# A change to a kernel

A Trainium2 kernel in raw Bass. Each change is traced through the code before it is run; then its result is given, and at the end why.

## The inputs

From the reference program:

~~~python
kernel_name = 'mk_seq_postln_d1_jaxref_r8_6c5482'
~~~

The reference program's inputs, by name, type and shape:

~~~text
L0_attn_x: float32 [32, 256, 128]
L0_attn_W_attn: float32 [384, 128]
L0_attn_W_proj: float32 [128, 128]
L0_attn_lora_attn_A: float32 [128, 64]
L0_attn_lora_attn_B: float32 [64, 384]
L0_attn_lora_proj_A: float32 [128, 64]
L0_attn_lora_proj_B: float32 [64, 128]
L0_attn_bn_gamma: float32 [384]
L0_attn_bn_beta: float32 [384]
L0_ffn_router_ln_scale: float32 [128]
L0_ffn_router_ln_bias: float32 [128]
L0_ffn_router_w: float32 [8, 128]
L0_ffn_router_b: float32 [8]
L0_ffn_expert_ln_scale: float32 [8, 128]
L0_ffn_expert_ln_bias: float32 [8, 128]
L0_ffn_w1: float32 [8, 512, 128]
L0_ffn_b1: float32 [8, 512]
L0_ffn_w2: float32 [8, 128, 512]
L0_ffn_b2: float32 [8, 128]
~~~

## The kernel

This version passes the check below. Parts that the changes do not touch are left out, as marked.

~~~python
import math
from contextlib import ExitStack
import concourse.bass as bass
from concourse import mybir
F32 = mybir.dt.float32
BF16 = mybir.dt.bfloat16
F16 = mybir.dt.float16
I32 = mybir.dt.int32
U32 = mybir.dt.uint32
ALU = mybir.AluOpType
ACT = mybir.ActivationFunctionType
AXX = mybir.AxisListType.X
P = 128
# ... lines 14 to 16 left out
EPS_FFN = 1e-6
class Progress:
    def __init__(self, eng, sem):
        self.eng, self.sem, self.base, self.n = eng, sem, 0, 0
    def did(self, ins):
        ins.then_inc(self.sem, 1)
        self.n += 1
    def settle(self, at=None):
        self.eng.wait_ge(self.sem, self.base + (self.n if at is None else at))
def wait(eng, sem, value):
    if isinstance(value, int) and value <= 0:
        return
    eng.wait_ge(sem, value)
def run_steps(eng, step, total, unroll, front, back, progress=None, per_loop=0):
# ... lines 31 to 33 left out
    if loops:
# ... lines 35 to 41 left out
                assert progress.n - start == per_loop, (progress.n - start, per_loop)
        if progress:
# ... lines 44 to 54 stand in the diff
    TPB = T // P
    CAP = NTOK + P
# ... lines 57 to 60 left out
    NPART = E + 1
# ... lines 62 to 64 left out
    DATA, FIRST, TOK, MEAN, ROOT, ROOT0 = E, E + P, E + P + 1, E + P + 2, E + P + 3, E + P + 4
    XW = ROOT0 + 1
    VW = E + P
# ... lines 68 to 70 left out
    with ExitStack() as ctx:
        def sb(name, shape, dt=F32):
            return ctx.enter_context(nc.sbuf_tensor(name, shape, dt))
        def sem(name):
            return ctx.enter_context(nc.semaphore(name))
        bank = [ctx.enter_context(nc.psum_tensor(f"bank{i}", [P, 512], F32)) for i in range(8)]
        xT = sb("xT", [P, NTOK])
        x_all = sb("x_all", [P, NT, XW])
        w1T = sb("w1T", [P, E, H])
        w2T = sb("w2T", [P, E, HC, P])
# ... lines 81 to 83 left out
        def carver(region):
            used = [0]
            def carve(shape):
                n, at = 1, used[0]
# ... lines 88 to 96 left out
        ident = sb("ident", [P, P])
        ident_b = sb("ident_b", [P, P], BF16)
        mask_b = sb("mask_b", [P, 2 * P], BF16)
        before = sb("before", [P, P], F16)
        not_before = sb("not_before", [P, P], F16)
        ones_h = sb("ones_h", [P, P], F16)
        ones = sb("ones", [P, P])
        ones_b = sb("ones_b", [P, P], BF16)
        zeros = sb("zeros", [P, P])
        inv_c = sb("inv_c", [1, P])
# ... lines 107 to 131 stand in the diff
        scr3 = sb("scr3", [P, 3, P])
        bn = sb("bn", [P, 5, 3])
# ... lines 134 to 136 left out
        s_cov, s_proj, s_var, s_rstd, s_qk, s_m, s_vw, s_mt, s_cv = [sem(n) for n in (
            "s_cov", "s_proj", "s_var", "s_rstd", "s_qk", "s_m", "s_vw", "s_mt", "s_cv")]
        wpmT = sb("wpmT", [P, P])
        wp2 = sb("wp2", [P, P])
# ... lines 141 to 144 left out
        wvvT = sb("wvvT", [P, E + VW])
        cv = sb("cv", [P, VW])
        cv3 = sb("cv3", [P, TPB * (E + VW)], BF16)
# ... lines 148 to 172 stand in the diff
        nmax, rsum = sb("nmax", [P, 2, TPB]), sb("rsum", [P, U, TPB])
        rinv = sb("rinv", [P, 2, TPB])
# ... lines 175 to 187 left out
        (s_z, s_v, s_zs, s_vs, s_sc, s_mx, s_p, s_pt, s_pts, s_y, s_oh, s_rk, s_pos, s_mv6, s_ln, s_rr, s_ge,
         s_yr) = [sem(n) for n in (
            "s_z", "s_v", "s_zs", "s_vs", "s_sc", "s_mx", "s_p", "s_pt", "s_pts", "s_y", "s_oh", "s_rk",
            "s_pos", "s_mv6", "s_ln", "s_rr", "s_ge", "s_yr")]
        s_scat = [sem(f"s_scat{i}") for i in range(ROWS)]
        n0_h = sb("n0_h", [P, E], F16)
        n0 = sb("n0", [P, E])
        base = sb("base", [P, 2, NPART])
# ... lines 196 to 221 left out
        LATE_GE = 2
        s_padd = [sem("s_padd0"), sem("s_padd1")]
        XR, YR = 4, 16
# ... lines 225 to 244 left out
        s_comb, s_mv, s_pw, s_sh, s_os, s_out = [sem(n) for n in ("s_comb", "s_mv", "s_pw", "s_sh", "s_os", "s_out")]
        s_scaled, s_first = sem("s_scaled"), sem("s_first")
        s_yb = [sem(f"s_yb{i}") for i in range(U)]
        s_own_dve, s_own_pool = sem("s_own_dve"), sem("s_own_pool")
        def own_wait(eng, s_own):
            eng.sem_inc(s_own, 1)
        out_v = out.rearrange("b (j p) c -> b p j c", p=P)
        y_v = ybuf[0:2 * NTOK, :].rearrange("(b t p k) c -> b p t (k c)", t=TPB, p=P, k=2)
        zero_col = sb("zero_col", [P, 1])
        def x_row(b, t):
            return x_all[:, b * TPB + t, DATA:DATA + P]
        def x_cols(b, t, first, end):
            return x_all[:, b * TPB + t, first:end]
        def of_batch(b):
            return slice(b * TPB, (b + 1) * TPB)
# ... lines 260 to 275 stand in the diff
                sp.dma_start(queue[DUMMY:DUMMY + E * P, :].rearrange("(a p) c -> p a c", p=P),
                             pad_rows[:, g * E:(g + 1) * E, :]).then_inc(s_zero, 16)
            def pad(g, e):
                end = sp.value_load(ends_i[0:1, g, e:e + 1], min_val=e * CAP, max_val=e * CAP + NTOK)
                sp.dma_start(queues[g][bass.ds(end, P), :], pad_rows[:, g * E + e, :]).then_inc(s_padd[g], 16)
            def group_ready(g, n_batch):
                for q in range(ROWS):
                    sp.wait_ge(s_scat[q], SCAT * len(range(q, n_batch, ROWS)))
                sp.wait_ge(s_padd[g], 16 * E)
            def load_rows(j, slot, queue):
                wait(sp, s_gt, j - XR + 1)
                wait(sp, s_ix, j - XR + 1)
                row = sp.value_load(tab_row[0:1, bass.ds(j, 1)], min_val=0, max_val=DUMMY + (E - 1) * P)
                sp.dma_start(xg[:, slot], queue[bass.ds(row, P), :]).then_inc(s_xg[slot], 16)
            sp.wait_ge(s_pad, 1)
            sp.wait_ge(s_pad2, 1)
# ... lines 292 to 294 left out
            sp.wait_ge(s_tab, 1)
            sp.wait_ge(s_sc, NB)
# ... lines 297 to 310 left out
            def results_written(n_tiles):
                for q in range(YR):
                    sp.wait_ge(s_yo[q], 16 * len(range(q, n_tiles, YR)))
            group_ready(1, NB)
            sp.wait_ge(s_tab, 2)
# ... lines 316 to 335 left out
                store(n)
            sp.wait_ge(s_out, 16 * NB)
# ... lines 338 to 343 stand in the diff
            pg.did(pool.memset(ones_h[:], 1.0))
# ... lines 345 to 352 stand in the diff
            pg.did(pool.iota(iota_e[:], [[1, E]], base=0, channel_multiplier=0, allow_small_or_imprecise_dtypes=True))
            pg.did(pool.iota(g_iota[:], [[1, NPART]], base=1, channel_multiplier=0,
                             allow_small_or_imprecise_dtypes=True))
            for g in range(2):
                pg.did(pool.iota(look[:, g, 1, 0:E], [[1, E]], base=0, channel_multiplier=0,
# ... lines 358 to 372 left out
            pg.did(pool.affine_select(out=ident[:], in_=ones[:], pattern=[[-1, P]], compare_op=ALU.is_equal,
                                      fill=0.0, base=0, channel_multiplier=1))
            pg.did(pool.affine_select(out=ident_b[:], in_=ones_b[:], pattern=[[-1, P]], compare_op=ALU.is_equal,
# ... lines 376 to 381 stand in the diff
                                      fill=0.0, base=0, channel_multiplier=1))
            pg.settle()
            pool.sem_inc(s_const, 1)
            pg.did(pool.memset(pad_rows[:, :, 0:P], 0.0))
            pg.did(pool.memset(pad_rows[:, :, P:P + 1], -1.0))
# ... lines 387 to 390 left out
            pool.sem_inc(s_rows, 1)
# ... lines 392 to 394 left out
            pg.did(pool.iota(pad_rows[:, :, P + 1:P + 2], [[P, 2 * E], [0, 1]], base=2 * NTOK + 2 * E * P,
                             channel_multiplier=1, allow_small_or_imprecise_dtypes=True))
            pg.settle()
            pool.sem_inc(s_pad2, 1)
            def scatter(b):
                pool.wait_ge(s_pos, b + 1)
                own_wait(pool, s_own_pool)
                for t in range(TPB):
                    for c in range(2):
                        pool.indirect_dma_start(
                            out=queues[b >= NB0], out_offset=bass.IndirectOffsetOnAxis(pos_i[:, b, t, c:c + 1], 0),
                            in_=x_all[:, b * TPB + t, DATA:DATA + W], in_offset=None).then_inc(s_scat[b % ROWS], 16)
# ... lines 407 to 418 left out
            def add_scaled(n):
# ... lines 420 to 422 left out
                pool.tensor_tensor(rows, rows, yb[:, n % U, :, 0, :], ALU.add).then_inc(s_comb, 1)
            BETWEEN = 6
            for j in range(NTILE0):
# ... lines 426 to 428 left out
                if j == 24:
                    last = slice((NB - LATE_GE) * TPB, NT)
                    pool.wait_ge(s_gd, 1)
                    pool.tensor_tensor(ge[:, last], e_col[:, 0:LATE_GE * TPB], gd[:, last], ALU.pow).then_inc(s_gel, 1)
# ... lines 433 to 445 left out
            root(NB - 1)
        s_fold_pe, s_fold_dve = sem("s_fold_pe"), sem("s_fold_dve")
# ... lines 448 to 500 stand in the diff
                              stop=(r == NT - 1))
# ... lines 502 to 525 stand in the diff
            mm(tally, ones_h[:], base_h[:].rearrange("p t e -> p (t e)"), start=True, stop=False,
               skip_group_check=True)
            def rank_rest(s):
                for t in range(TPB):
# ... lines 530 to 535 stand in the diff
                wait(pe, s_vs, b)
                mm(bank[1][:, 0:TPB * (E + VW)], ones_b[:], cv3[:], start=True, stop=False)
            def start_scores(b):
                wait(pe, s_p, b - 1)
                mm(bank[2 + b % 2][:, 0:2 * P], ident_b[:], mask_b[:], start=True, stop=False)
            def make_v(b):
                for t in range(TPB):
                    last = mm(bank[1][:, t * (E + VW):(t + 1) * (E + VW)], xT[:, b * T + t * P:b * T + (t + 1) * P],
                              wvvT[:], start=False, stop=(t == TPB - 1))
                last.then_inc(s_v, 1)
            def scores(b, s):
# ... lines 547 to 549 left out
                mm(sc[:, 0:P], zT[:, s, 0:P], x0, start=False, stop=False)
                mm(sc[:, P:2 * P], zT[:, s, P:T], x1, start=False, stop=True)
                mm(sc[:, 2 * P:3 * P], zT[:, s, P:T], x0, start=True, stop=True).then_inc(s_sc, 1)
            def attend_step(k, q, use, known):
# ... lines 554 to 565 stand in the diff
                if has[-1]:
                    make_z(k + 1)
                    start_v(k + 1)
                    start_scores(k + 1)
                if has[4]:
                    b, s = k - 4, k % 2
                    pe.wait_ge(s_oh, b + 1)
                    wait(pe, s_pos, b)
# ... lines 574 to 577 left out
                    add(1, before, m_sum[:, s, 1, :], start=False, stop=False).then_inc(s_rk, 1)
                if has[-1]:
                    make_v(k + 1)
                if has[1]:
# ... lines 582 to 587 stand in the diff
                if has[-1]:
                    scores(k + 1, (q + 1) % 2)
                if has[1]:
# ... lines 591 to 593 left out
                    wait(pe, s_yr, b)
                    v0, v1 = vs[:, (q - 1) % U, 0, :], vs[:, (q - 1) % U, 1, :]
# ... lines 596 to 607 stand in the diff
                    spread_table(0)
            def spread_table(g):
                pe.wait_ge(s_tabp, g + 1)
                for kind in range(2):
                    mm(bank[6][0:1, kind * P:(kind + 1) * P], tab_p[:, g, kind:kind + 1], ident[:], start=True,
                       stop=True)
                mm(bank[6][:, 2 * P:3 * P], ones[:], tab_d[:, g, :], start=True, stop=True).then_inc(s_tabt, 1)
# ... lines 615 to 620 stand in the diff
                if known is None or known < NTILE:
                    pe.wait_ge(s_xn, k + 1)
                    wait(pe, s_gts, k - 1)
                    tr(bank[q % 2][:, 0:P], xg[:, q % XR, 0:P], ident[:]).then_inc(s_gt, 1)
                if known is None or 0 <= known - 1 < NTILE:
# ... lines 626 to 628 left out
                    wait(pe, s_hs, j - 1)
                    for h in range(HC):
                        last = mm(bank[2 + s][:, h * P:(h + 1) * P], w1c[:, (q - 1) % XR, h * P:(h + 1) * P],
                                  xgT[:, s, :], start=True, stop=True)
                    last.then_inc(s_h, 1)
                if known is None or 0 <= known - 2 < NTILE:
                    j, s = k - 2, q % 2
                    pe.wait_ge(s_hs, j + 1)
                    wait(pe, s_ys, j - 1)
                    if known == 3:
                        pe.wait_ge(s_yr, NB)
                    for h in range(HC):
                        last = mm(bank[4 + s][:, 0:P], hs[:, s, h, :],
                                  w2T[:, bass.ds(e, 1), h, :].rearrange("p a d -> p (a d)"),
                                  start=(h == 0), stop=(h == HC - 1))
                    last.then_inc(s_yy, 1)
# ... lines 645 to 655 left out
                ffn_step(k, k % (2 * XR), k // (2 * XR), k)
        @block.scalar
# ... lines 658 to 690 stand in the diff
                wait(act, s_sc, b - 1)
                cp(zT[:, b % 2, :], bank[0][:, 0:T], bias=u_z[:]).then_inc(s_zs, 1)
            def copy_v(b):
                act.wait_ge(s_v, b + 1)
                wait(act, s_y, b - U + 1)
                from_x = bank[1][:, 0:2 * (E + VW)].rearrange("p (t c) -> p t c", t=TPB)
                cp(x_all[:, of_batch(b), 0:E], from_x[:, :, 0:E])
                cp(vs[:, b % U], from_x[:, :, E:E + VW]).then_inc(s_vs, 1)
            def roots(b):
# ... lines 700 to 703 left out
                act.activation(lnv[:, s, :, 0], var, ACT.Ln, bias=eps_1[:],
                               scale=1.0 + EPS_FFN).then_inc(s_ln, 1)
                act.wait_ge(s_ln, b + 1)
                act.activation(x_all[:, of_batch(b), ROOT:ROOT0 + 1], lnv[:, s], ACT.Exp, scale=-0.5).then_inc(s_rr, 1)
            def attend_step(k, q, use, known):
# ... lines 709 to 715 stand in the diff
                    copy_v(k + 1)
                if has[1]:
                    b, s = k - 1, (k - 1) % 2
# ... lines 719 to 728 stand in the diff
                    wait(act, s_pt, b - 1)
                    wait(act, s_yr, b - U + 1)
                    act.activation(pr[:, s, 0, :], bank[2 + s][:, 0:P], ACT.Exp, bias=nmax[:, s, 0:1],
                                   accum_out=rsum[:, b % U, 0:1])
                    act.activation(pr[:, s, 1:3, :].rearrange("p t c -> p (t c)"), bank[2 + s][:, P:3 * P], ACT.Exp,
                                   bias=nmax[:, s, 1:2], accum_out=rsum[:, b % U, 1:2]).then_inc(s_p, 1)
# ... lines 735 to 742 left out
            def fetch_w1(k, q):
                e = act.value_load(tab_e[0:1, bass.ds(k, 1)], min_val=0, max_val=E - 1)
                wait(act, s_h, k - XR + 1)
                cp(w1c[:, q % XR, :], w1T[:, bass.ds(e, 1), :].rearrange("p a h -> p (a h)"),
                   bias=zero_col[:]).then_inc(s_w1s, 1)
            def ffn_step(k, q, use, known):
                if known is None or known < NTILE:
                    act.wait_ge(s_gt, k + 1)
                    wait(act, s_h, k - 1)
                    cp(xgT[:, q % 2, :], bank[q % 2][:, 0:P], bias=one_col[:]).then_inc(s_gts, 1)
# ... lines 753 to 759 left out
            def norm(n):
                act.wait_ge(s_sh, n + 1)
                for t in range(TPB):
                    row = x_all[:, n * TPB + t, DATA:DATA + P]
                    last = act.activation(row, row, ACT.Identity, bias=sh7[:, n % U, t:t + 1],
                                          scale=r7[:, n % U, t:t + 1])
                last.then_inc(s_os, 1)
            def scale_second(n):
                act.wait_ge(s_yb[n % U], (n // U) * 16 + 16)
                for t in range(TPB):
                    row = yb[:, n % U, t, 0, :]
                    last = act.activation(row, row, ACT.Identity, bias=zero_col[:],
                                          scale=gates[:, n * TPB + t, 1:2])
# ... lines 773 to 801 left out
        def _(v):
            pg = Progress(v, s_dve)
# ... lines 804 to 855 stand in the diff
                op(v.tensor_tensor_reduce(scr3[:, g, :], pj[:, g, 0:P], wn[:, g, :], 1.0, EPS_BN, ALU.mult, ALU.add,
                                          bn[:, MSQ, g:g + 1]))
            op(v.tensor_copy(bn[:, MEAN_Y, :], pj[:, :, P]))
            pg.settle()
# ... lines 860 to 867 stand in the diff
            op(v.scalar_tensor_tensor(out=s01[:], in0=bn[:, SCALE, 0:1], scalar=float(C) ** -0.5, in1=bn[:, SCALE, 1:2],
                                      op0=ALU.mult, op1=ALU.mult))
            op(v.tensor_tensor(bn[:, SQ, :], bn[:, MEAN_Y, :], bn[:, SCALE, :], ALU.mult))
# ... lines 871 to 877 left out
            v.sem_inc(s_qk, 1)
# ... lines 879 to 881 left out
            v.sem_inc(s_qk, 1)
# ... lines 883 to 886 left out
            v.sem_inc(s_mt, 1)
            v.wait_ge(s_vw, 1)
# ... lines 889 to 895 stand in the diff
                                 cvp[32 * n:32 * n + 1, n, :].unsqueeze(1).to_broadcast([1, TPB, VW])))
# ... lines 897 to 905 stand in the diff
                if known == COUNT0:
                    pg.settle()
                    with nc.allow_low_precision(reason="whole numbers up to 2 * NT"):
                        v.tensor_reduce(n0_h[:], oh_all[:, 0:NB0 * TPB].rearrange("p t k e -> p e (t k)"),
                                        AXX, ALU.add).then_inc(s_n0, 1)
                b2, s2, b3, s3, b4 = k - 2, k % 2, k - 3, (k - 3) % 2, k - 4
# ... lines 912 to 933 left out
                if has[2]:
                    v.wait_ge(s_y, b2 + 1)
                    pg.settle()
                    for t in range(TPB):
                        last = v.scalar_tensor_tensor(
# ... lines 939 to 961 left out
                if has[2]:
                    pg.settle(made_st)
                    for t in range(TPB):
                        last = v.bn_aggr(x_cols(b2, t, MEAN, MEAN + 2), st6[:, t, :])
# ... lines 966 to 981 left out
                if has[4]:
                    pg.settle(made_ohr)
                    with nc.allow_low_precision(reason="whole numbers below 2**24"):
                        v.tensor_reduce(pos_i[:, b4], ohr[:], AXX, ALU.add).then_inc(s_pos, 1)
# ... lines 986 to 989 left out
                    op(v.reciprocal(rinv[:, (k - 1) % 2, :], rsum[:, (k - 1) % U, :]))
                if has[3]:
# ... lines 992 to 999 stand in the diff
                                   ALU.logical_shift_right))
                pg.settle()
                v.sem_inc(s_pad, 1)
# ... lines 1003 to 1025 left out
            def take_table(g):
                here = slice(g * NTILE0, g * NTILE0 + N_TILES[g])
# ... lines 1028 to 1132 left out
            def combine_late(n):
                if n < NB:
                    v.wait_ge(s_yb[n % U], (n // U) * 16 + 16)
                    for ins in add_rows(n, 1):
                        last = ins
# ... lines 1138 to 1160 left out
NAMES = ("x", "W_attn", "W_proj", "lora_attn_A", "lora_attn_B", "lora_proj_A", "lora_proj_B", "bn_gamma", "bn_beta")
FFN_NAMES = ("router_ln_scale", "router_ln_bias", "router_w", "router_b", "expert_ln_scale", "expert_ln_bias",
             "w1", "b1", "w2", "b2")
def kernel(**inputs):
    import numpy as np
# ... lines 1166 to 1175 stand in the diff
    build(nc, *args, out)
    r = run_bass_kernel_spmd(nc, [arrays], core_ids=[0])
    return r.results[0]["out"]
~~~

## The check

Each version is built for the chip and then run in the instruction-level simulator with its race detector on. The run must end, and the outputs must be finite and agree with the reference within bounds. A version can fail by a data race, a semaphore race, a deadlock, NaN or inf, wrong values, a read of memory that it has not written, or a refusal by the build. The simulator fills memory that was never written with NaN and refuses most reads of bytes that still belong to an earlier tile.

## Change 1, to the kernel above

~~~diff
--- before.py
+++ after.py
@@ -44,11 +44,10 @@
             progress.base, progress.n = 0, start + loops * per_loop
     for k in range(front + loops * unroll, total):
         step(k, k % unroll, k // unroll, k)
-def build(nc, x, w_attn, w_proj, la_a, la_b, lp_a, lp_b, gamma, beta, r_ls, r_lb, r_w, r_b,
-          e_ls, e_lb, w1, b1, w2, b2, out):
+def build(nc, x, x_t, wide, low, r_b, w1_t, b1_rows, w2_t, b2, out):
     NB, T, C = x.shape
-    E, H, _ = w1.shape
-    R = la_a.shape[1]
+    _, E, H = w1_t.shape
+    R = low.shape[0]
     HC = H // P
     NTOK = NB * T
     NT = NTOK // P
@@ -107,25 +106,31 @@
         iota_e = sb("iota_e", [P, E])
         part = sb("part", [P, 1])
         one_col = sb("one_col", [P, 1])
-        s_const = sem("s_const")
-        s_mat, s_par, s_go = sem("s_mat"), sem("s_par"), sem("s_go")
-        N_MAT, N_PARAM = 6, 6
+        N_SMALL, N_WARM = 3, 7
+        s_const, s_b1f, s_wr = sem("s_const"), sem("s_b1f"), sem("s_wr")
+        s_small, s_go = sem("s_small"), sem("s_go")
         s_dve, s_pool = sem("s_dve"), sem("s_pool")
         CH = 4
         NCH = NT // CH
         pad_rows = sb("pad_rows", [P, 2 * E, W])
         s_x = [sem(f"s_x{c}") for c in range(NCH)]
-        s_one, s_tr, s_ev, s_gram = sem("s_one"), sem("s_tr"), sem("s_ev"), sem("s_gram")
+        s_xt = [sem(f"s_xt{c}") for c in range(NCH)]
+        s_one, s_gram, s_warm = sem("s_one"), sem("s_gram"), sem("s_warm")
         x_chunks = x.rearrange("b t c -> (b t) c").rearrange("(n j p) c -> n p j c", j=CH, p=P)
-        wa = sb("wa", [P, 3, P])
-        wp = sb("wp", [P, P])
-        aA, aB = sb("aA", [P, R]), sb("aB", [R, 3 * P])
-        pA, pB = sb("pA", [P, R]), sb("pB", [R, P])
-        gb = sb("gb", [P, 2, 3])
-        rls, rlb = sb("rls", [P, 1]), sb("rlb", [P, 1])
-        rwT, rb = sb("rwT", [P, E]), sb("rb", [1, E])
-        aAT, pAT = sb("aAT", [R, P]), sb("pAT", [R, P])
-        wm = sb("wm", [P, 3, P])
+        wide_s, low_s = sb("wide_s", wide.shape), sb("low_s", low.shape)
+        def taker(tile):
+            at = [0]
+            def take(n):
+                at[0] += n
+                return tile[:, at[0] - n:at[0]]
+            return take
+        take = taker(wide_s)
+        waT, wp, wpT, rwT, lsT, ldT = take(3 * P), take(P), take(P), take(E), take(E), take(E)
+        gb = take(6).rearrange("p (n a) -> p n a", n=2)
+        rls, rlb = take(1), take(1)
+        take = taker(low_s)
+        aB, aAT, pB, pAT = take(3 * P), take(P), take(P), take(P)
+        rb = sb("rb", [1, E])
         wmT = sb("wmT", [P, 3 * P])
         wn = sb("wn", [P, 3, P])
         cov = sb("cov", [P, P + 1])
@@ -148,25 +153,20 @@
         cvp = sb("cvp", [P, 3, VW], BF16)
         rls_bc, rlb_bc = sb("rls_bc", [P, P]), sb("rlb_bc", [P, P])
         r_bias = sb("r_bias", [P, E])
-        w_rows = sb("w_rows", [P, 2 * E * H])
-        w2n = w_rows[:, 0:E * H].rearrange("p (e h) -> p e h", e=E)
-        w1n = w_rows[:, E * H:2 * E * H].rearrange("p (e k d) -> p e k d", e=E, k=HC)
-        EARLY_X = 12
-        FOLD_STEP, X_STEP = 1, 3
-        W_STEP = X_STEP + NCH - EARLY_X
-        W1_FIRST = 2
-        W_ORDER = [("w1", e) for e in range(W1_FIRST)] + [("w2", e) for e in range(E)] + [
-            ("w1", e) for e in range(W1_FIRST, E)]
-        def chunk_bank(c):
-            return (0, 1, 6)[c % 3] if c < 9 else (1, 6, 1)[c - 9] if c < EARLY_X else 6
-        def chunk_after(c):
-            return max([n + 1 for n in range(c) if chunk_bank(n) == chunk_bank(c)], default=0)
-        b1c = sb("b1c", [P, E * HC])
-        ls_bc, ld_bc = sb("ls_bc", [P, E * P]), sb("ld_bc", [P, E * P])
-        w1s = sb("w1s", [P, HC, P])
-        w1k = sb("w1k", [P, HC])
+        w1r = sb("w1r", [P, E, H])
+        dl = sb("dl", [P, E])
+        fold_l = sb("fold_l", [P, E, P])
+        b1f = sb("b1f", [P, H])
+        b1p = sb("b1p", [P, H], BF16)
+        b1s = sb("b1s", [P, H], BF16)
+        own = sb("own", [P, E])
+        warm = sb("warm", [P, P])
+        pick_b = sb("pick_b", [P, E, P], BF16)
+        W1_FIRST = 3
+        def fold_bank(e):
+            return bank[(6, 4, 5)[e] if e < W1_FIRST else 6]
         s_w1 = [sem(f"s_w1_{e}") for e in range(E)]
-        s_w2, s_ls, s_w1p, s_wt, s_wc = [sem(n) for n in ("s_w2", "s_ls", "s_w1p", "s_wt", "s_wc")]
+        s_w2, s_wt, s_wc, s_dl, s_fl, s_b1s = [sem(n) for n in ("s_w2", "s_wt", "s_wc", "s_dl", "s_fl", "s_b1s")]
         U = 4
         zT = sb("zT", [P, 2, T])
         vs = sb("vs", [P, U, TPB, VW])
@@ -260,16 +260,22 @@
         block = ctx.enter_context(nc.Block())
         @block.sync
         def _(sp):
-            def load_w1(e):
-                sp.dma_start(w1n[:, e], w1[e].rearrange("(p k) d -> p k d", k=HC)).then_inc(s_w1[e], 16)
             def load_chunk(c):
                 sp.dma_start(x_all[:, c * CH:(c + 1) * CH, DATA:DATA + P], x_chunks[c]).then_inc(s_x[c], 16)
-            for c in range(NCH):
+            def load_columns(c):
+                here = slice(c * CH * P, (c + 1) * CH * P)
+                sp.dma_start(xT[:, here], x_t[:, here]).then_inc(s_xt[c], 16)
+            for c in range(0, NCH, 2):
                 load_chunk(c)
+            load_columns(0)
             for e in range(E):
-                load_w1(e)
+                sp.dma_start(w1r[:, e], w1_t[:, e]).then_inc(s_w1[e], 16)
+                if e >= W1_FIRST:
+                    load_columns(e - W1_FIRST + 1)
+            for c in range(E - W1_FIRST + 1, NCH):
+                load_columns(c)
             for e in range(E):
-                sp.dma_start(w2n[:, e, :], w2[e]).then_inc(s_w2, 16)
+                sp.dma_start(w2T[:, e], w2_t[:, e]).then_inc(s_w2, 16)
             sp.dma_start(b2_bc[:], b2.rearrange("e d -> (e d)").partition_broadcast(P)).then_inc(s_go, 16)
             sp.wait_ge(s_rows, 1)
             for g, queue in enumerate(queues):
@@ -338,6 +344,7 @@
         @block.gpsimd
         def _(pool):
             pg = Progress(pool, s_pool)
+            pool.memset(warm[:], 0.0).then_inc(s_warm, 1)
             pool.memset(x_all[:, :, FIRST:FIRST + 1], 1.0).then_inc(s_one, 1)
             pg.did(pool.memset(ones[:], 1.0))
             pg.did(pool.memset(ones_b[:], 1.0))
@@ -345,8 +352,7 @@
             pg.did(pool.memset(cv3[:], 0.0))
             pg.did(pool.iota(base_h[:], [[0, TPB], [CAP // P, E]], base=0, channel_multiplier=0,
                              allow_small_or_imprecise_dtypes=True))
-            pg.did(pool.memset(zeros[:], 0.0))
-            pg.did(pool.memset(inv_c[:], 1.0 / C))
+            pg.did(pool.memset(own[:], 0.0))
             pg.did(pool.memset(one_col[:], 1.0))
             pg.did(pool.memset(zero_col[:], 0.0))
             pg.did(pool.memset(mask_b[:], 0.0))
@@ -376,6 +382,10 @@
                                       fill=0.0, base=0, channel_multiplier=1))
             pg.did(pool.affine_select(out=mask_b[:], in_=mask_b[:], pattern=[[0, 2], [-1, P]], compare_op=ALU.is_ge,
                                       fill=MASKED, base=0, channel_multiplier=1))
+            for n in range(3):
+                pg.did(pool.affine_select(out=own[:], in_=own[:], pattern=[[-1, E]], compare_op=ALU.not_equal,
+                                          fill=1.0 / C, base=-32 * n, channel_multiplier=1))
+                pg.settle()
             pg.did(pool.affine_select(out=before[:], in_=ones_h[:], pattern=[[1, P]], compare_op=ALU.is_gt,
                                       fill=0.0, base=0, channel_multiplier=-1))
             pg.did(pool.affine_select(out=not_before[:], in_=ones_h[:], pattern=[[-1, P]], compare_op=ALU.is_ge,
@@ -448,53 +458,40 @@
         @block.tensor
         def _(pe):
             mm, tr = pe.matmul, pe.transpose
-            pe.wait_ge(s_one, 1)
             gram = bank[7][:, 0:P + 1]
+            pe.wait_ge(s_warm, 1)
+            for n in range(N_WARM):
+                mm(bank[6][:, 0:P], warm[:], warm[:], start=True, stop=True)
             def fold_round(r):
                 wait(pe, s_fold_dve, r)
                 if r == 0:
+                    pe.wait_ge(s_small, 16 * N_SMALL)
+                    for a in range(3):
+                        mm(bank[4][:, a * P:(a + 1) * P], aB[:, a * P:(a + 1) * P], aAT, start=True, stop=True)
+                    last = mm(bank[2][:, 0:P], pB, pAT, start=True, stop=True)
+                else:
                     pe.wait_ge(s_const, 1)
-                    pe.wait_ge(s_mat, 16 * N_MAT)
-                    tr(bank[5][0:R, 0:P], aA[:], ident[:])
-                    last = tr(bank[5][0:R, P:2 * P], pA[:], ident[:])
-                elif r == 1:
-                    mm(bank[3][:, 0:3 * P], aAT[:], aB[:], start=True, stop=True)
-                    mm(bank[2][:, 0:P], wp[:], ident[:], start=True, stop=False)
-                    last = mm(bank[2][:, 0:P], pB[:], pAT[:], start=False, stop=True)
-                elif r == 2:
-                    for a in range(3):
-                        tr(bank[4][:, a * P:(a + 1) * P], wm[:, a, :], ident[:])
-                    mm(bank[2][:, P:2 * P], wp[:], wpmT[:], start=True, stop=True)
-                    last = mm(bank[2][:, 2 * P:3 * P], wpmT[:], wp[:], start=True, stop=True)
-                else:
-                    mm(bank[2][:, 3 * P:3 * P + E], rls_bc[:], rwT[:], start=True, stop=True)
-                    mm(bank[2][:, 3 * P + E:3 * P + 2 * E], rlb_bc[:], rwT[:], start=True, stop=False)
+                    mm(bank[2][:, P:2 * P], wp, wpmT[:], start=True, stop=True)
+                    mm(bank[2][:, 2 * P:3 * P], wpmT[:], wp, start=True, stop=True)
+                    mm(bank[2][:, 3 * P:3 * P + E], rls_bc[:], rwT, start=True, stop=True)
+                    mm(bank[2][:, 3 * P + E:3 * P + 2 * E], rlb_bc[:], rwT, start=True, stop=False)
                     mm(bank[2][:, 3 * P + E:3 * P + 2 * E], ones[0:1, :], rb[:], start=False, stop=True)
                     for g in range(3):
                         last = tr(bank[5][:, g * P:(g + 1) * P], wmT[:, g * P:(g + 1) * P], ident[:])
                 last.then_inc(s_fold_pe, 1)
-            ROUND_AFTER_CHUNK = {4: 0, 6: 1, 9: 2, 12: 3}
-            def transpose_chunk(c):
-                wait(pe, s_ev, chunk_after(c))
-                for t in range(CH):
-                    last = tr(bank[chunk_bank(c)][:, t * P:(t + 1) * P], x_all[:, c * CH + t, DATA:DATA + P], ident[:])
-                last.then_inc(s_tr, 1)
-            def transpose_weights(n):
-                kind, e = W_ORDER[n]
-                if n == 0:
-                    pe.wait_ge(s_ev, NCH)
-                wait(pe, s_wc, n)
-                if kind == "w1":
-                    pe.wait_ge(s_w1p, e + 1)
-                else:
-                    pe.wait_ge(s_w2, 16 * E)
-                by_part = w2n[:, e, :].rearrange("d (p k) -> d k p", k=HC)
-                for h in range(HC):
-                    last = tr(bank[6][:, h * P:(h + 1) * P], w1n[:, e, h, :] if kind == "w1" else by_part[:, h, :],
-                              ident[:])
-                last.then_inc(s_wt, 1)
+            ROUND_AFTER_CHUNK = {4: 0, 8: 1}
+            def fold_w1(e):
+                pe.wait_ge(s_w1[e], 16)
+                if e == 0:
+                    pe.wait_ge(s_fl, 1)
+                    pe.wait_ge(s_b1s, 1)
+                wait(pe, s_wc, e if e > W1_FIRST else e - W1_FIRST + 1)
+                mm(fold_bank(e)[:], fold_l[:, e, :], w1r[:, e], start=True, stop=False)
+                mm(fold_bank(e)[:], pick_b[:, e, :], b1s[:], start=False, stop=True).then_inc(s_wt, 1)
             for c in range(NCH):
                 pe.wait_ge(s_x[c], 16)
+                if c == 0:
+                    pe.wait_ge(s_one, 1)
                 for t in range(CH):
                     r = c * CH + t
                     last = mm(gram, x_all[:, r, DATA:DATA + P], x_all[:, r, DATA:DATA + P + 1], start=(r == 0),
@@ -502,24 +499,20 @@
                 if c in ROUND_AFTER_CHUNK:
                     fold_round(ROUND_AFTER_CHUNK[c])
             last.then_inc(s_gram, 1)
-            for c in range(2):
-                transpose_chunk(c)
             pe.wait_ge(s_cov, 1)
-            mm(bank[2][:, 3 * P + 2 * E:3 * P + 3 * E], wp2[:], wvvT[:, 0:E], start=True, stop=True)
             for g in range(3):
                 last = mm(bank[3][:, g * (P + 1):(g + 1) * (P + 1)], wmT[:, g * P:(g + 1) * P], cov[:], start=True,
                           stop=True)
             last.then_inc(s_proj, 1)
-            for c in range(2, 9):
-                transpose_chunk(c)
+            mm(bank[2][:, 3 * P + 2 * E:3 * P + 3 * E], wp2[:], wvvT[:, 0:E], start=True, stop=True).then_inc(s_wr, 1)
+            for e in range(W1_FIRST):
+                fold_w1(e)
             pe.wait_ge(s_qk, 1)
             mm(bank[2][:, 0:P], wn[:, 0, :], wn[:, 1, :], start=True, stop=True)
             mm(bank[2][:, P:P + 1], wn[:, 1, :], t01[:], start=True, stop=True).then_inc(s_m, 1)
             pe.wait_ge(s_qk, 2)
             mm(bank[3][:, 0:VW], wn[:, 2, :], wp2T[:], start=True, stop=True)
             mm(bank[3][:, VW:2 * VW], tv_bc[:], wp2T[:], start=True, stop=True).then_inc(s_vw, 1)
-            for c in range(9, EARLY_X - 1):
-                transpose_chunk(c)
             tally = bank[7][:, 0:TPB * E]
             def add(t, weights, m, **kw):
                 return mm(bank[7][:, t * E:(t + 1) * E], weights[:], m, skip_group_check=True, **kw)
@@ -530,6 +523,8 @@
                     add(t, not_before, m_sum[:, s, t, :], start=False, stop=False)
                 return add(0, ones_h, m_sum[:, s, 1, :], start=False, stop=False)
             def make_z(b):
+                if b % (CH // TPB) == 0:
+                    pe.wait_ge(s_xt[b * TPB // CH], 16)
                 wait(pe, s_zs, b)
                 mm(bank[0][:, 0:T], MT[:], xT[:, b * T:(b + 1) * T], start=True, stop=True).then_inc(s_z, 1)
             def start_v(b):
@@ -554,12 +549,9 @@
                 has = {d: known is None or 0 <= known - d < NB for d in (-1, 1, 4)}
                 if known == 0:
                     pe.wait_ge(s_mt, 1)
-                    pe.wait_ge(s_ev, chunk_after(9))
                     make_z(0)
-                    transpose_chunk(EARLY_X - 1)
                     start_scores(0)
                     scores(0, 0)
-                    pe.wait_ge(s_ev, EARLY_X)
                     pe.wait_ge(s_cv, 1)
                     start_v(0)
                     make_v(0)
@@ -582,6 +574,8 @@
                     b, s = k - 1, (q - 1) % 2
                     pe.wait_ge(s_p, b + 1)
                     wait(pe, s_pts, b)
+                    if known == 1:
+                        pe.wait_ge(s_wc, W1_FIRST)
                     for n in range(3):
                         last = tr(bank[4][:, n * P:(n + 1) * P], pr[:, s, n, :], ident[:])
                     last.then_inc(s_pt, 1)
@@ -596,12 +590,10 @@
                     mm(bank[5][:, 0:VW], prT[:, s, 0, :], v0, start=True, stop=True)
                     mm(bank[5][:, VW:2 * VW], prT[:, s, 2, :], v0, start=True, stop=False)
                     mm(bank[5][:, VW:2 * VW], prT[:, s, 1, :], v1, start=False, stop=True).then_inc(s_y, 1)
-                if X_STEP <= k < W_STEP:
-                    transpose_chunk(EARLY_X + k - X_STEP)
-                elif W_STEP <= k < W_STEP + 2 * E:
-                    transpose_weights(k - W_STEP)
+                if k + W1_FIRST < E:
+                    fold_w1(k + W1_FIRST)
                 if known == COUNT0:
-                    pe.wait_ge(s_wc, 2 * E)
+                    pe.wait_ge(s_wc, E)
                     pe.wait_ge(s_n0, 1)
                     mm(bank[6][:, 3 * P:3 * P + E], ones_h[:], n0_h[:], start=True, stop=True).then_inc(s_n0t, 1)
                 if known == COUNT0 + 2:
@@ -615,6 +607,7 @@
             run_steps(pe, attend_step, NB + 2, U, NB + 2, 0)
             pe.wait_ge(s_vs, NB)
             pe.wait_ge(s_tab, 1)
+            pe.wait_ge(s_w2, 16 * E)
             def ffn_step(k, q, use, known):
                 if known is None or known >= 2:
                     e = pe.value_load(tab_e[0:1, bass.ds(k - 2, 1)], min_val=0, max_val=E - 1)
@@ -658,33 +651,25 @@
         def _(act):
             def cp(out_, in_, bias=0.0):
                 return act.activation(out_, in_, ACT.Identity, bias=bias)
+            act.dma_start(low_s[:], low).then_inc(s_small, 16)
+            act.dma_start(wide_s[:], wide).then_inc(s_small, 16)
+            act.dma_start(rb[:], r_b.unsqueeze(0)).then_inc(s_small, 16)
             act.preload_act_table_set("natural_log_exp_and_others")
-            for dst, src in ((aA[:], la_a), (pA[:], lp_a), (aB[:], la_b), (pB[:], lp_b), (wp[:], w_proj),
-                             (wa[:], w_attn.rearrange("(i a) c -> i a c", a=3))):
-                act.dma_start(dst, src).then_inc(s_mat, 16)
-            with nc.allow_non_contiguous_dma(reason="small parameters, transposed"):
-                for dst, src in ((rls[:], r_ls.unsqueeze(1)), (rlb[:], r_lb.unsqueeze(1)),
-                                 (rb[:], r_b.unsqueeze(0)), (rwT[:], r_w.rearrange("e d -> d e")),
-                                 (gb[:, 0, :], gamma.rearrange("(a p) -> p a", p=P)),
-                                 (gb[:, 1, :], beta.rearrange("(a p) -> p a", p=P))):
-                    act.dma_start(dst, src).then_inc(s_par, 16)
-                act.wait_ge(s_x[11], 16)
-                act.dma_start(b1c[:].rearrange("p (e k) -> p e k", e=E),
-                              b1.rearrange("e (p k) -> p e k", k=HC)).then_inc(s_ls, 16)
-            for dst, src in ((ls_bc[:], e_ls), (ld_bc[:], e_lb)):
-                act.dma_start(dst, src.rearrange("e d -> (e d)").partition_broadcast(P)).then_inc(s_ls, 16)
+            for c in range(1, NCH, 2):
+                act.dma_start(x_all[:, c * CH:(c + 1) * CH, DATA:DATA + P], x_chunks[c]).then_inc(s_x[c], 16)
+                if c == 3:
+                    act.dma_start(b1f[:], b1_rows).then_inc(s_b1f, 16)
             act.wait_ge(s_const, 1)
-            def copy_chunk(c):
-                act.wait_ge(s_tr, c + 1)
-                cp(xT[:, c * (CH * P):(c + 1) * (CH * P)], bank[chunk_bank(c)][:], bias=zero_col[:]).then_inc(s_ev, 1)
-            def copy_weights(n):
-                act.wait_ge(s_wt, n + 1)
-                kind, e = W_ORDER[n]
-                dst = w1T[:, e, :] if kind == "w1" else w2T[:, e].rearrange("p h d -> p (h d)")
-                last = cp(dst, bank[6][:], bias=zero_col[:])
-                last.then_inc(s_wc, 1)
-            for c in range(EARLY_X - 1):
-                copy_chunk(c)
+            act.wait_ge(s_dl, 1)
+            for e in range(E):
+                last = act.activation(fold_l[:, e, :], ident[:], ACT.Identity, bias=dl[:, e:e + 1],
+                                      scale=lsT[:, e:e + 1])
+            last.then_inc(s_fl, 1)
+            def copy_w1(e):
+                act.wait_ge(s_wt, e + 1)
+                cp(w1T[:, e, :], fold_bank(e)[:], bias=zero_col[:]).then_inc(s_wc, 1)
+            for e in range(W1_FIRST):
+                copy_w1(e)
             act.wait_ge(s_mt, 1)
             def copy_z(b):
                 act.wait_ge(s_z, b + 1)
@@ -709,7 +694,6 @@
                 has = {d: 0 <= k - d < NB for d in (-1, 0, 1, 2, 4)}
                 if k == 0:
                     copy_z(0)
-                    copy_chunk(EARLY_X - 1)
                     copy_v(0)
                 if has[-1]:
                     copy_z(k + 1)
@@ -719,10 +703,8 @@
                     act.wait_ge(s_pt, b + 1)
                     wait(act, s_y, b - 1)
                     cp(prT[:, s].rearrange("p t c -> p (t c)"), bank[4][:, 0:3 * P]).then_inc(s_pts, 1)
-                if X_STEP < k <= W_STEP:
-                    copy_chunk(EARLY_X + k - 1 - X_STEP)
-                elif W_STEP < k <= W_STEP + 2 * E:
-                    copy_weights(k - 1 - W_STEP)
+                if 0 < k <= E - W1_FIRST:
+                    copy_w1(k - 1 + W1_FIRST)
                 if has[0]:
                     b, s = k, k % 2
                     act.wait_ge(s_mx, b + 1)
@@ -804,52 +786,49 @@
             def op(ins):
                 pg.did(ins)
             v.wait_ge(s_const, 1)
-            def of_expert(bc, e):
-                return bc[:, e * P:(e + 1) * P].unsqueeze(1).to_broadcast([P, HC, P])
-            def fold_expert(e, part):
-                w = w1n[:, e]
-                if part == 0:
-                    v.wait_ge(s_w1[e], 16)
-                    for k in range(HC):
-                        op(v.tensor_tensor_reduce(w1s[:, k, :], w[:, k, :], ld_bc[:, e * P:(e + 1) * P], 1.0 / C,
-                                                  b1c[:, e * HC + k:e * HC + k + 1], ALU.mult, ALU.add,
-                                                  w1k[:, k:k + 1]))
-                elif part == 1:
-                    op(v.tensor_tensor(w, w, of_expert(ls_bc, e), ALU.mult))
-                    pg.settle()
-                else:
-                    v.tensor_tensor(w, w, w1k[:].unsqueeze(2).to_broadcast([P, HC, P]), ALU.add).then_inc(s_w1p, 1)
             def fold_round(r):
                 v.wait_ge(s_fold_pe, r + 1)
                 if r == 0:
-                    op(v.tensor_copy(aAT[:], bank[5][0:R, 0:P]))
-                    op(v.tensor_copy(pAT[:], bank[5][0:R, P:2 * P]))
-                elif r == 1:
-                    op(v.tensor_tensor(wm[:].rearrange("p a c -> p (a c)"), bank[3][:, 0:3 * P],
-                                       wa[:].rearrange("p a c -> p (a c)"), ALU.add))
-                    op(v.tensor_copy(wpmT[:], bank[2][:, 0:P]))
-                elif r == 2:
-                    op(v.tensor_copy(wmT[:].rearrange("c (i a) -> c a i", a=3),
-                                     bank[4][:, 0:3 * P].rearrange("c (a i) -> c a i", a=3)))
+                    op(v.tensor_tensor(wmT[:].rearrange("c (i a) -> c a i", a=3),
+                                       bank[4][:, 0:3 * P].rearrange("c (a i) -> c a i", a=3),
+                                       waT.rearrange("c (i a) -> c a i", a=3), ALU.add))
+                    op(v.tensor_tensor(wpmT[:], bank[2][:, 0:P], wpT, ALU.add))
+                else:
                     op(v.tensor_copy(wp2T[:, E:VW], bank[2][:, P:2 * P]))
                     op(v.tensor_copy(wp2[:], bank[2][:, 2 * P:3 * P]))
-                    v.wait_ge(s_par, 16 * N_PARAM)
-                    op(v.tensor_scalar(rls_bc[:], ones[:], rls[:], 1.0 / C, ALU.mult, ALU.mult))
-                    op(v.tensor_scalar(rlb_bc[:], ones[:], rlb[:], None, ALU.mult))
-                else:
                     op(v.tensor_copy(wn[:].rearrange("p a c -> p (a c)"), bank[5][:, 0:3 * P]))
-                    op(v.scalar_tensor_tensor(out=wvvT[:, 0:E], in0=rwT[:], scalar=rls[:],
+                    op(v.scalar_tensor_tensor(out=wvvT[:, 0:E], in0=rwT, scalar=rls,
                                               in1=bank[2][:, 3 * P:3 * P + E], op0=ALU.mult, op1=ALU.subtract))
                     op(v.tensor_copy(r_bias[:], bank[2][:, 3 * P + E:3 * P + 2 * E]))
                 pg.settle()
                 v.sem_inc(s_fold_dve, 1)
-            for r in range(4):
-                fold_round(r)
+            v.wait_ge(s_small, 16 * N_SMALL)
+            op(v.tensor_tensor(dl[:], ldT, lsT, ALU.subtract))
+            op(v.tensor_scalar(rls_bc[:], ones[:], rls, 1.0 / C, ALU.mult, ALU.mult))
+            op(v.tensor_scalar(rlb_bc[:], ones[:], rlb, None, ALU.mult))
+            pg.settle()
+            op(v.tensor_scalar(dl[:], dl[:], 1.0 / C, None, ALU.mult))
+            pg.settle()
+            v.sem_inc(s_dl, 1)
+            op(v.tensor_copy(pick_b[:], own[:].unsqueeze(2).to_broadcast([P, E, P])))
+            fold_round(0)
+            v.wait_ge(s_b1f, 16)
+            op(v.tensor_copy(b1p[:], b1f[:]))
+            pg.settle()
+            op(v.tensor_copy(b1s[0:32, :], b1p[0:32, :]))
+            op(v.tensor_tensor(b1f[:], b1f[:], b1p[:], ALU.subtract))
+            pg.settle()
+            fold_round(1)
+            op(v.tensor_copy(b1p[:], b1f[:]))
+            pg.settle()
+            op(v.tensor_copy(b1s[32:64, :], b1p[32:64, :]))
+            op(v.tensor_tensor(b1f[:], b1f[:], b1p[:], ALU.subtract))
+            pg.settle()
+            op(v.tensor_copy(b1s[64:P, :], b1f[64:P, :]))
+            pg.settle()
+            v.sem_inc(s_b1s, 1)
             v.wait_ge(s_gram, 1)
             v.tensor_scalar(cov[:], bank[7][:, 0:P + 1], 1.0 / NTOK, None, ALU.mult).then_inc(s_cov, 1)
-            v.wait_ge(s_ls, 48)
-            op(v.tensor_tensor(ld_bc[:], ld_bc[:], ls_bc[:], ALU.subtract))
-            op(v.tensor_scalar(b1c[:], b1c[:], 1.0 / C, None, ALU.mult))
             v.wait_ge(s_proj, 1)
             pj = bank[3][:, 0:3 * (P + 1)].rearrange("p (g c) -> p g c", g=3)
             for g in range(3):
@@ -860,8 +839,8 @@
             op(v.tensor_tensor(bn[:, SQ, :], bn[:, MEAN_Y, :], bn[:, MEAN_Y, :], ALU.mult))
             pg.settle()
             v.tensor_tensor(bn[:, MSQ, :], bn[:, MSQ, :], bn[:, SQ, :], ALU.subtract).then_inc(s_var, 1)
+            v.wait_ge(s_wr, 1)
             op(v.tensor_copy(wp2T[:, 0:E], bank[2][:, 3 * P + 2 * E:3 * P + 3 * E]))
-            fold_expert(0, 0)
             v.wait_ge(s_rstd, 1)
             op(v.tensor_tensor(bn[:, SCALE, :], rstd[:], gb[:, 0, :], ALU.mult))
             pg.settle()
@@ -889,7 +868,7 @@
             op(v.tensor_copy(cv[:], bank[3][:, VW:2 * VW]))
             op(v.tensor_copy(wvvT[:, E:E + VW], bank[3][:, 0:VW]))
             pg.settle()
-            for n in range(3):
+            def split_constant(n):
                 op(v.tensor_copy(cvp[:, n, :], cv[:]))
                 pg.settle()
                 op(v.tensor_copy(cv3[32 * n:32 * n + 1, :].rearrange("p (t c) -> p t c", t=TPB)[:, :, E:E + VW],
@@ -897,9 +876,7 @@
                 if n < 2:
                     op(v.tensor_tensor(cv[:], cv[:], cvp[:, n, :], ALU.subtract))
                 pg.settle()
-            v.sem_inc(s_cv, 1)
-            fold_expert(0, 1)
-            fold_expert(0, 2)
+            split_constant(0)
             rkb = bank[7][:, 0:TPB * E].rearrange("p (t e) -> p t e", e=E)
             def attend_step(k, q, use, known):
                 has = {d: 0 <= k - d < NB for d in (0, 1, 2, 3, 4)}
@@ -992,8 +969,10 @@
                     pg.settle(made_oh)
                     v.tensor_tensor(m_sum[:, s3], oh_all[:, of_batch(b3), 0, :], oh_all[:, of_batch(b3), 1, :],
                                     ALU.add).then_inc(s_oh, 1)
-                if 0 <= k - FOLD_STEP < 3 * (E - 1):
-                    fold_expert(1 + (k - FOLD_STEP) // 3, (k - FOLD_STEP) % 3)
+                if known == 0:
+                    for n in range(1, 3):
+                        split_constant(n)
+                    v.sem_inc(s_cv, 1)
             N_TILES = (NTILE0, NTILE - NTILE0)
             def list_group(g):
                 op(v.tensor_scalar(tiles_s[:, g, :], tiles_i[:, g, :], P.bit_length() - 1, None,
@@ -1166,10 +1145,32 @@
     import concourse.bacc as bacc
     from concourse.bass_utils import run_bass_kernel_spmd
     nc = bacc.Bacc("TRN2", target_bir_lowering=False, num_devices=1)
+    attn = {n: np.asarray(inputs["L0_attn_" + n]) for n in NAMES}
+    ffn = {n: np.asarray(inputs["L0_ffn_" + n]) for n in FFN_NAMES}
+    n_exp, hidden, width = ffn["w1"].shape
+    def by_column(a):
+        return a.reshape(-1, width).T
+    b1_rows = np.zeros((P, hidden), ffn["b1"].dtype)
+    for at in (0, 32, 64):
+        b1_rows[at:at + n_exp] = ffn["b1"]
+    laid = {
+        "x": attn["x"],
+        "x_t": attn["x"].reshape(-1, width).T,
+        "wide": np.concatenate([attn["W_attn"].T, attn["W_proj"], attn["W_proj"].T, ffn["router_w"].T,
+                                ffn["expert_ln_scale"].T, ffn["expert_ln_bias"].T, by_column(attn["bn_gamma"]),
+                                by_column(attn["bn_beta"]), by_column(ffn["router_ln_scale"]),
+                                by_column(ffn["router_ln_bias"])], axis=1),
+        "low": np.concatenate([attn["lora_attn_B"], attn["lora_attn_A"].T, attn["lora_proj_B"],
+                               attn["lora_proj_A"].T], axis=1),
+        "r_b": ffn["router_b"],
+        "w1_t": ffn["w1"].transpose(2, 0, 1),
+        "b1_rows": b1_rows,
+        "w2_t": ffn["w2"].reshape(n_exp, width, hidden // P, P).transpose(3, 0, 2, 1),
+        "b2": ffn["b2"],
+    }
     arrays, args = {}, []
-    for name in ["L0_attn_" + n for n in NAMES] + ["L0_ffn_" + n for n in FFN_NAMES]:
-        a = np.ascontiguousarray(inputs[name])
-        arrays[name] = a
+    for name, a in laid.items():
+        arrays[name] = np.ascontiguousarray(a)
         args.append(nc.dram_tensor(name, a.shape, mybir.dt.from_np(a.dtype), kind="ExternalInput").ap())
     shape = inputs["L0_attn_x"].shape
     out = nc.dram_tensor("out", shape, F32, kind="ExternalOutput").ap()
~~~

### Trace

1. The diff, in order.
- `build` takes host-laid tensors; E and H come from `w1_t`, R from `low`.
- Semaphores: `s_mat`, `s_par`, `s_tr`, `s_ev`, `s_ls`, `s_w1p` go. `s_small`, `s_xt`, `s_b1f`, `s_wr`, `s_warm`, `s_dl`, `s_fl`, `s_b1s` come.
- Parameters become slices of `wide_s` and `low_s`.
- `w_rows` and the broadcast tiles go. `w1r`, `fold_l`, `b1f/b1p/b1s`, `own`, `pick_b`, `warm` come; `fold_bank` picks banks 6, 4, 5, then 6.
- sync: even x chunks, `xT`, `w1r`, `w2T` by DMA.
- gpsimd: `warm`, `own` filled; memsets of `zeros`, `inv_c` dropped.
- tensor: warm matmuls, two fold rounds, `fold_w1`, `make_z` waits on `s_xt`.
- scalar: three small loads, odd chunks, `fold_l`, `copy_w1`.
- vector: new folds, bias split, `split_constant` 1 and 2 moved into step 0.
- host: arrays laid out.

2. Layout. `laid` gives x, x_t, wide, low, r_b, w1_t, b1_rows, w2_t, b2, the order of `build`. `wide` is W_attn.T (3P), W_proj, W_proj.T, rwT, lsT, lbT, gamma 3, beta 3, and two columns. The `take` calls are 3P, P, P, E, E, E, 6, 1, 1, so they match. `low` is B, A.T, B, A.T, matching `aB, aAT, pB, pAT`.

3. Does the attention weight keep its value? Before, wm[i,a,c] = W[3i+a,c] + sum_r aA[i,r]aB[r,aP+c], then a transpose. Now `mm(bank[4][:, a * P:(a + 1) * P], aB[...], aAT)` gives [c,i] = sum_r aB[r,aP+c]aA[i,r], and `waT` viewed "c a i" adds W[3i+a,c]. Equal. `wpmT` is pB.T@pAT + W_proj.T, also equal. Each add has one PSUM input.

4. Does the hidden order agree between w1 and w2? It was h = 4p+k for both. Now `w1T[:, e, :]` is natural, so block k lane p is h = kP+p. `reshape(n_exp, width, hidden // P, P).transpose(3, 0, 2, 1)` gives [p,e,k,d] with h = kP+p. The permutation is the same on both sides.

5. The w1 fold. The old form was w·ls + (sum_d w(lb-ls) + b1)/C. New `fold_l[c,e,d]` = ident[c,d]·ls[c] + dl[c], with dl = (ld-ls)/C. The matmul gives ls[d]w[d,h] + sum_c dl[c]w[c,h]. For b1, `own` is 1/C where p - e - 32n = 0. `pick_b` spreads that over output lanes, so the sum is b1s[e] + b1s[32+e] + b1s[64+e], over C. The value 1/128 is exact in bf16. The parts are high, middle and remainder: `b1f` is reduced on all rows twice, and rows 64 on take what is left. `b1_rows` places b1 at 0, 32, 64. The value is right.

6. Ordering inside that split. `b1p` is copied and settled; `b1s[0:32]` and the subtraction are settled; `fold_round(1)` follows; then `b1p` is rewritten, settled, `b1s[32:64]` and the subtraction settled, `b1s[64:P]` settled, `s_b1s` incremented. VectorE needs a semaphore for a same-engine read after write (the Trainium skill, "VectorE: DVE Perf Modes"), and each such pair has `pg.settle()` between. `dl` in place is settled twice.

7. Who writes what `fold_w1(0)` reads? `fold_l`: scalar after `s_const` and `s_dl`, released by `s_fl`. `pick_b`: settled in round 0, before `s_b1s`. `w1r`: `s_w1[e]`, one DMA each. `own`: its memset sits beside that of `mask_b`, whose in-place select comes earlier; the settle between them is in left-out lines. Its three selects are each settled, before the scatter stage reads anything. However, `s_const` is raised after them, which is what the vector engine waits on, so `pick_b` is covered.

8. Round order. Round 0 follows chunk 4 and waits `s_small` 48, all three DMAs in full. Round 1 follows chunk 8, waits `s_fold_dve` 1 and `s_const`. `rls_bc` and `rlb_bc` were settled before that increment. `wmT`, `wpmT` come from round 0. Chunks 1 and 3 are issued by scalar before any of its waits, so no cycle. `s_one` is waited at c = 0 before the FIRST column is read.

9. PSUM banks. Does `fold_w1(1)` overwrite bank 4 while vector reads it? The read ended before `s_fold_dve` 1, which round 1 waited. Bank 5 was read in round 1, before `s_b1s`. Bank 6 held only warm matmuls. A collision between two engines needs both on one bank and quadrant (the Trainium skill, "PSUM — Partial Sum Buffer"). Step 1's transposes into bank 4 wait `s_wc` 3; bank 5 is written after them. For e=3 the wait is 1 (bank 6 copied); for e=4 it is 4, for e=7 it is 7. Each names the preceding bank 6 user.

10. Do `fold_w1` and `copy_w1` lock? PE step 0 issues e=3; scalar step 1 copies 3 after `s_pts`. PE step 1 issues e=4 after it has issued the transposes and y, needing `s_wc` 4. Scalar step 1 reaches that copy through `s_pt` 1, issued earlier in PE step 1. Last: PE step 4 issues e=7, scalar step 5 copies it. `COUNT0` needs `s_wc` = E. Old `W_STEP` work ran 2E steps past step 7 with a wait for `s_wc` = 2E at `COUNT0`, so `COUNT0` lies well beyond 5.

11. Bank 2 around `wp2`. The matmul follows `s_cov`, after vector's round 1 reads. `v.wait_ge(s_wr, 1)` guards its read; the next PE write of bank 2 waits `s_qk`, which follows a later settle. Bank 3 is not touched by it.

12. The moved constant is the chief deadlock suspect. PE step 0 runs `make_z(0)`, `start_scores(0)`, `scores(0, 0)`, then `pe.wait_ge(s_cv, 1)`. Vector reaches the increment at the end of its step 0, where only `has[0]` is true; its row-maximum work needs `s_sc` 1, already issued. Scalar does `copy_z(0)` before `copy_v(0)`, so the scores do not need v. The `has[0]` lines are left out, yet the maximum is taken from scores alone. `start_scores(1)` into bank 3 follows the `s_cv` wait, so vector's bank 3 reads are over. Closed.

13. `xT`. `make_z(b)` waits at even b for chunk b/2: b=0 on 0, b=2 on 1, b=NB-1 rides on its pair's wait. `make_v` and `scores` follow on the same queue. Loads: `load_columns(0)`, then e-2 for e ≥ 3, then from E-2 to NCH-1, so every chunk is loaded once. `w2T` is waited as `16 * E` before the FFN.

14. Dropped `zeros` and `inv_c` memsets: the tensors stay declared. No printed line reads either; left-out lines might, and that is not decidable here. `w_rows` likewise. Space falls: about 32 KiB of `w_rows` and 8 KiB of broadcasts go, against about 16 KiB of `w1r` and smaller tiles.

15. Weighing. Nothing found fails on the printed lines. The riskiest new access is `fold_w1` reusing banks 4, 5 and 6, closed by `s_fold_dve` 1 for bank 4, by `s_b1s` for bank 5 and by `wait(pe, s_wc, ...)` for bank 6; `pe.wait_ge(s_wc, W1_FIRST)` guards the later use of banks 4 and 5 by step 1. The remaining doubt is an unseen use of `zeros` or `inv_c`. The forecast is that the version passes.

Verdict before the run: it passes the check (chance of passing: 84 in 100).

### Result

The version passed the check.

## Why change 1 passed

A near version failed with a data race:

~~~text
RaceCondition: Single-core race (core 0)
WRITE(pick_b) without proper synchronization with prior op READ(pick_b) which is PE instruction #7, but this WRITE is only synchronized with PE instructions through #0.
Prior Instruction I-3461 :  PE Matmult out=[dt.float32@bank6_set:[[512, 128], [1, 128]]] in=[dt.bfloat16@pick_b_set:[[1024, 128], [1, 128]], dt.bfloat16@pick_b_set:[[1024, 128], [1, 128]]] start_tensor_calc=True stop_tensor_calc=True tile_size=(128, 128) tile_position=(0, 0) 
Current Instruction I-15712 : DVE TensorCopy out=[dt.bfloat16@pick_b_set:[[1024, 128], [1, 1024]]] in=[dt.float32@own_set:[[8, 128], [1, 8], [0, 128]]]  update:S[s_dve]++1
~~~

From that version to this one:

~~~diff
--- before.py
+++ after.py
@@ -161,4 +161,5 @@
         b1s = sb("b1s", [P, H], BF16)
         own = sb("own", [P, E])
+        warm = sb("warm", [P, P])
         pick_b = sb("pick_b", [P, E, P], BF16)
         W1_FIRST = 3
@@ -344,5 +345,5 @@
         def _(pool):
             pg = Progress(pool, s_pool)
-            pool.memset(pick_b[:, 0, :], 0.0).then_inc(s_warm, 1)
+            pool.memset(warm[:], 0.0).then_inc(s_warm, 1)
             pool.memset(x_all[:, :, FIRST:FIRST + 1], 1.0).then_inc(s_one, 1)
             pg.did(pool.memset(ones[:], 1.0))
@@ -461,5 +462,5 @@
             pe.wait_ge(s_warm, 1)
             for n in range(N_WARM):
-                mm(bank[6][:, 0:P], pick_b[:, 0, :], pick_b[:, 0, :], start=True, stop=True)
+                mm(bank[6][:, 0:P], warm[:], warm[:], start=True, stop=True)
             def fold_round(r):
                 wait(pe, s_fold_dve, r)
~~~

The easiest place to break is the warm-up at the head of the tensor queue. Seven matmuls (`N_WARM` = 7) wait only on `s_warm`. DVE writes `pick_b` after `s_const` and `s_small`, before `fold_round(0)` makes its first wait on `s_fold_pe`. No semaphore from PE therefore precedes that write.

This version keeps it right with `warm = sb("warm", [P, P])` and `mm(bank[6][:, 0:P], warm[:], warm[:], ...)`. Pool writes `warm` once, PE waits for that, and no printed line writes it again, so the late reads need no fence.

The near version used `pick_b[:, 0, :]` as both operands. The message names exactly that pair: PE matmult I-3461 into bank 6 reading `pick_b`, PE instruction #7 (likely the last of the seven), and DVE TensorCopy I-15712 from `own`, synchronized with PE only through #0. The deciding rule is the message's: a write must be ordered after an earlier read on another engine.

The later readers, `fold_w1`, wait on `s_b1s`, raised after the copy is settled. The warm results are discarded, because `fold_w1(0)` restarts bank 6 on the same queue. By the code, the near version's race would likely not change the output on a chip (not run).

The trace in hindsight. The forecast was right, but no step examined the place where the near version broke. Step 7 found the writer of `pick_b` and its release through `s_b1s`; it did not ask who reads the warm operand or whether its bytes are rewritten. Step 9 mentions the warm matmuls only for bank 6. Steps 9, 10 and 12 close the bank reuse and the moved `s_cv`; their waits recount correctly (1, 4, 7 for e = 3, 4, 7).

Step 10's "past step 7" rests on 16 chunks, a value not printed; step 12 rests on left-out row-maximum lines. Step 14 left `zeros` and `inv_c` open; the pass settles that no unwritten read of them was met in the simulator.

To carry over. When warm-up matmuls are added ahead of a queue's other work, check that their operand is not a tensor another engine writes later without first waiting on the tensor engine, even if the warm results are discarded.
